# A change to a kernel

A Trainium2 kernel in raw Bass. Each change is traced through the code before it is run; then its result is given, and at the end why.

## The inputs

From the reference program:

~~~python
kernel_name = 'mk_seq_postln_d1_jaxref_r4_62a1d0'
~~~

The reference program's inputs, by name, type and shape:

~~~text
L0_attn_x: float32 [8, 512, 512]
L0_attn_in_proj_w: float32 [1536, 512]
L0_attn_in_proj_b: float32 [1536]
L0_attn_short_w: float32 [1536, 1, 3]
L0_attn_short_b: float32 [1536]
L0_attn_mlp_w0: float32 [64, 3]
L0_attn_mlp_b0: float32 [64]
L0_attn_sin_freq: float32 [1, 64]
L0_attn_mlp_w1: float32 [64, 64]
L0_attn_mlp_b1: float32 [64]
L0_attn_mlp_w2: float32 [64, 64]
L0_attn_mlp_b2: float32 [64]
L0_attn_mlp_w3: float32 [512, 64]
L0_attn_filter_bias: float32 [512]
L0_attn_out_proj_w: float32 [512, 512]
L0_attn_out_proj_b: float32 [512]
L0_ffn_wq_gate: int32 [1408, 512]
L0_ffn_s_gate: float32 [1408]
L0_ffn_wq_up: int32 [1408, 512]
L0_ffn_s_up: float32 [1408]
L0_ffn_wq_down: int32 [512, 1408]
L0_ffn_s_down: float32 [512]
~~~

## The kernel

This version passes the check below. Parts that the changes do not touch are left out, as marked.

~~~python
from contextlib import ExitStack
import concourse.bass as bass
from concourse import mybir
P = 128
NSEQ, L, D = 8, 512, 512
HID = 1408
TB = L // P
CB = D // P
HB = HID // P
TAPS = 3
ORDER = 64
HALVES = 2 * NSEQ
W = 2 * P
EPS = 1e-5
ZERO_POINT = 128.0
V, X1, X0 = 0, 1, 2
COLS = {V: 2, X1: 1, X0: 0}
MAGIC = 12582912.0
TWO_PI = 6.283185307179586
TWO_PI_HI = 6.28125
PI_BELOW = 3.1415925
LN1, LN2 = 0, 1
# ... lines 23 to 27 left out
ALU = mybir.AluOpType
ACT = mybir.ActivationFunctionType
NFLOAT, NCODE, CODE_SLOTS, TEMPS = 17, 35, 5, 4
def unit(n, beat):
    m, q = (n - 4, HB - 2 + beat) if beat < 2 else (n - 3, beat - 2)
    return (m, q) if 0 <= m < HALVES else None
def before(m, q):
    return (m, q - 1) if q else (m - 1, HB - 1)
PAIRS_OF_BEAT = [[(0, 0)], [(0, 1), (0, 2)], [(0, 3)], [(1, 1)], [(1, 2)], [(1, 3)], [(2, 2)], [(2, 3)], [(3, 3)], [], []]
PROJECTION_OF_BEAT = {1: (0, V), 2: (0, X1), 3: (1, V), 4: (1, X1), 5: (0, X0), 6: (1, X0)}
INVERSE_OF_BEAT = {2: 0, 5: 1, 8: 2}
SPECTRUM_OF_BEAT = {0: (0, 1), 3: (2,), 6: (3,)}
LAST = HALVES - 1
BY_DMA = range(1, HALVES - 3)
BY_SQUARES = range(2, NSEQ)
SQUARE = 32
# ... lines 44 to 62 left out
READER = {"ip": "conv", "iv": "y", "op": "ln1", "tv": "vsplit", "xt": "xsplit", "x2t": "x2split"}
def readers(products):
    steps = []
    for kind, *at in products:
        steps += [(READER[kind], *at)]
        if kind == "ip" and at[2] == X1:
            steps += [("v1", at[0], at[1])]
    return steps
# ... lines 71 to 154 left out
STAGE_OF_BEAT = {0: (2, 3), 1: (4, 5, 6), 2: (7, 8), 3: (9, 10), 4: (11, 12), 5: (13, 14), 6: (15, ), 7: (16, )}
SPEC_OF_BEAT = {(0, 6): 0, (0, 7): 1, (0, 8): 2, (1, 0): 3}
def setup_steps(n, beat):
    steps = []
    if n == 0:
        steps += {1: [("sin", 0), ("warm", 2, 2), ("net", 1), ("arg", 1)], 2: [("sin", 1), ("arg", 2)], 3: [("net", 2), ("sin", 2)],
                  4: [("kmm", d) for d in range(TB)]}.get(beat, [])
        steps += [("stage", k) for k in STAGE_OF_BEAT.get(beat, ())]
    if (n, beat) in SPEC_OF_BEAT:
        steps += [("spec", SPEC_OF_BEAT[n, beat], r) for r in range(2)]
    first, after = ((beat - 5, beat - 4), (6 + (3 * beat) // 2, 6 + (3 * beat + 3) // 2),
                    (22 + (3 * beat) // 2, 22 + (3 * beat + 3) // 2))[n] if n < 3 else (NCODE, NCODE)
    return steps + [("code", k) for k in range(max(first, 0), min(after, NCODE))]
FILLING = {
# ... lines 169 to 202 left out
    ("resid", 1, 1): [("conv", 3, 0, 2), ("iv", 2, 2)],
    ("conv", 3, 1, 2): [("gu", 0, 6)],
    ("dn", 0, 4): [("y", 2, 2)],
    ("acc", 2, 3, 3, 1): [("op", 1, 1), ("ln1", 1, 1)],
    ("silu", 0, 9): [("tv", 3, 1), ("dn", 0, 8)],
    ("acc", 3, 0, 0, 0): [("vsplit", 3, 1)],
    ("acc", 3, 0, 0, 1): [("gu", 0, 10)],
    ("hlo", 0, 9): [("ip", 4, 0, 0), ("dn", 0, 9), ("conv", 4, 0, 0)],
    ("iv", 2, 3): [("gu", 1, 0)],
    ("acc", 3, 0, 1, 1): [("ip", 4, 0, 1), ("silu", 1, 0), ("hhi", 1, 0)],
    ("hlo", 0, 10): [("hmul", 1, 0)],
    ("acc", 3, 0, 2, 1): [("gu", 1, 1), ("hlo", 1, 0)],
    ("iv", 3, 0): [("conv", 4, 0, 1)],
}
EMPTYING = {
    ("acc", 15, 0, 3, 1): [("ln2", 12, 0), ("x2add", 12, 0)],
    ("hlo", 13, 0): [("mul", 15, 1, 1, 0), ("acc", 15, 1, 1, 0), ("mul", 15, 1, 1, 1), ("acc", 15, 1, 1, 1)],
    ("z", 15, 0): [("gu", 13, 2)],
    ("silu", 13, 8): [("gu", 13, 9)],
    ("wdload", 14, 0): [("wdload", 14, 1)],
    ("ln2", 13, 1): [("stat", LN2, 13, 0)],
    ("hlo", 14, 1): [("gu", 14, 2)],
    ("silu", 14, 2): [("op", 15, 0)],
    ("hlo", 14, 10): [("gu", 15, 0)],
    ("gu", 15, 1): [("gu", 15, 2)],
    ("norm", LN2, 14): [("hlo", 15, 3)],
    ("hlo", 15, 5): [("hmul", 15, 6)],
    ("hhi", 15, 6): [("gu", 15, 7)],
    ("dn", 15, 5): [("dn", 15, 6), ("gu", 15, 8)],
    ("wdload", 15, 6): [("gu", 15, 9), ("dn", 15, 7)],
    ("hhi", 15, 8): [("gu", 15, 10)],
}
def moved(steps, follows):
    out, gone = [], {s for group in follows.values() for s in group}
    for s in steps:
        if s not in gone:
            out += [s, *follows.get(s, ())]
    assert len(out) == len(steps)
    return out
def program():
    steps = [("warm", 0, 8), ("xt", 0, 0), ("xt", 0, 1), ("xsplit", 0, 0), ("xsplit", 0, 1), ("stage", 0), ("xt", 0, 2),
             ("xt", 0, 3), ("xsplit", 0, 2), ("xsplit", 0, 3), ("stage", 1), ("net", 0), ("arg", 0), ("bias", ),
             ("warm", 1, 6)]
    for n in range(HALVES + 4):
        for beat in range(HB):
            now = beat_steps(n, beat)
            at = next((k for k, s in enumerate(now) if s[0] == "mul"), len(now)) if n in (1, 2) else len(now)
            steps += now[:at] + setup_steps(n, beat) + now[at:]
    return moved(steps, {**FILLING, **EMPTYING})
def count(steps, *kinds):
    return {s: k for k, s in enumerate(s for s in steps if s[0] in kinds)}
def build(nc, x, win, wout, wg, wu, wd, fwd, shifted, inv, decay, z_pos, w0, w1, w2, w3, net_cols, fbias,
          conv_w, conv_cols, gate_cols, up_cols, down_row, out_row, identity, out):
    ctx = ExitStack()
    with ctx:
        def sb(name, shape, dt):
            return ctx.enter_context(nc.sbuf_tensor(name, shape, dt))
        def sem(name):
            return ctx.enter_context(nc.semaphore(name))
# ... lines 262 to 266 left out
        win_hi, win_lo = (sb(f"win_{n}", [P, CB, 3 * D], F32R) for n in ("hi", "lo"))
        wout_hi, wout_lo = (sb(f"wout_{n}", [P, CB, D], F32R) for n in ("hi", "lo"))
        wg_sb, wu_sb = (sb(f"w{n}_sb", [P, CB, HID], BF16) for n in "gu")
        wd_sb = sb("wd_sb", [P, 3, D], F32R)
        fwd_hi, fwd_lo = (sb(f"fwd_{n}", [P, 2 * P], F32R) for n in ("hi", "lo"))
# ... lines 272 to 284 left out
        xT_hi, xT_lo = (sb(f"xT_{n}", [P, CB, L], F32R) for n in ("hi", "lo"))
# ... lines 286 to 288 left out
        vT_hi, vT_lo = (sb(f"vT_{n}", [P, TB, W], F32R) for n in ("hi", "lo"))
        acc = sb("acc", [P, TB, 2, W], F32)
        tmp = sb("tmp", [P, TEMPS, 2, W], F32)
        za_hi, za_lo = (sb(f"za_{n}", [P, 2, L], F32R) for n in ("hi", "lo"))
        zb_hi, zb_lo = (sb(f"zb_{n}", [P, 2, 2, P], F32R) for n in ("hi", "lo"))
        x2 = sb("x2", [P, TB, D], F32)
        x2T_hi, x2T_lo = (sb(f"x2T_{n}", [P, CB, L], F16) for n in ("hi", "lo"))
        hid = sb("hid", [P, 2, W], F32)
        parts = sb("parts", [P, 2, 2, D], F16)
        hid_hi, hid_lo = (sb(f"hid_{n}", [P, 2, W], F32R) for n in ("hi", "lo"))
# ... lines 299 to 301 left out
        gate_up = [ctx.enter_context(nc.psum_tensor(f"gate_up{n}", [P, 2, W], F32)) for n in range(2)]
        down = [ctx.enter_context(nc.psum_tensor(f"down{n}", [P, D], F32)) for n in range(2)]
        spectrum = [ctx.enter_context(nc.psum_tensor(f"spectrum{n}", [P, 2, W], F32)) for n in range(2)]
        bank = [ctx.enter_context(nc.psum_tensor(f"bank{n}", [P, D], F32)) for n in range(2)]
        wd_scratch = nc.dram_tensor("wd_scratch", (HID, D), F32).ap()
        ident_in, consts_in, taps_in, late_in, decay_in = (sem(f"{n}_in") for n in ("ident", "consts", "taps", "late", "decay"))
        w3_in, inv_in, parts_set, zeros_set, w_in = (sem(n) for n in ("w3_in", "inv_in", "parts_set", "zeros_set", "w_in"))
        staged = [sem(f"staged{n}") for n in range(4)]
        code_in = [sem(f"code_in{n}") for n in range(CODE_SLOTS)]
        wd_saved = [sem(f"wd_saved{n}") for n in range(CODE_SLOTS)]
        wd_in = [sem(f"wd_in{n}") for n in range(3)]
        x_in = [sem(f"x_in{n}") for n in range(TB)]
        res_in = [sem(f"res_in{n}") for n in range(TB)]
        stored = [sem(f"stored{n}") for n in range(TB)]
        stage_hi, stage_used, code_done = sem("stage_hi"), sem("stage_used"), sem("code_done")
        bias_step, half_set, table_set = sem("bias_step"), sem("half_set"), sem("table_set")
        net_mm, net_step, net_sin = sem("net_mm"), sem("net_step"), sem("net_sin")
        k_mm, k_done, filt_mm, filt_done = sem("k_mm"), sem("k_done"), sem("filt_mm"), sem("filt_done")
        bank_ready, spectrum_ready = sem("bank_ready"), sem("spectrum_ready")
        gate_up_ready, down_done = sem("gate_up_ready"), sem("down_done")
        bank_read, made_done = [sem(f"bank_read{n}") for n in range(4)], sem("made_done")
        temp_added = sem("temp_added")
        x_hi_done, x_lo_done, x_turned = sem("x_hi_done"), sem("x_lo_done"), sem("x_turned")
        tap2_done, tap1_done, v1_done = sem("tap2_done"), sem("tap1_done"), sem("v1_done")
        v_hi_done, z_hi_done, z_lo_done = sem("v_hi_done"), sem("z_hi_done"), sem("z_lo_done")
        res_biased, x2_hi_done, x2_lo_done = sem("res_biased"), sem("x2_hi_done"), sem("x2_lo_done")
        x2t_in = sem("x2t_in")
        half_down, tail_added, tail_normed = sem("half_down"), sem("tail_added"), sem("tail_normed")
        silu_done, h_done, h_hi_done, h_lo_done = sem("silu_done"), sem("h_done"), sem("h_hi_done"), sem("h_lo_done")
        ln_stat, ln_mean, ln_var, ln_rstd, ln_shift, ln_done = (
            [sem(f"ln{w}_{n}") for w in (1, 2)] for n in ("stat", "mean", "var", "rstd", "shift", "done"))
        def f32(ap):
            return ap.bitcast(F32)
        def flat(ap):
            return ap.rearrange("p a b -> p (a b)")
        def rows(kb):
            return slice(kb * P, (kb + 1) * P)
        floats = []
        for h in range(2):
            for t in (V, X1, X0):
                for c in range(2):
                    at0 = COLS[t] * D + h * W + c * P
                    cs = slice(at0, at0 + P)
                    src = win[:, cs].rearrange("(a p) c -> p a c", p=P)
# ... lines 346 to 348 left out
        for kb in range(CB):
            floats.append((wout[rows(kb), :], wout_hi[:, kb, :], wout_lo[:, kb, :]))
        def float_slot(k):
            src, hi, _ = floats[k]
            if len(src.shape) == 3:
                return x2[:, k % 4, :].rearrange("p (a c) -> p a c", a=CB)
            return x2[:, k % 4, :src.shape[-1]]
        codes, down_code = [], {}
        for a in range(0, HID, D):
# ... lines 358 to 361 left out
            for j in range(a // P, b // P):
                down_code[j] = len(codes)
                codes.append((wd[rows(j), :], D, None))
        code_slots = [flat(x2T_lo[:, 0:2, :].bitcast(F32)), flat(x2T_lo[:, 2:4, :].bitcast(F32)),
                      flat(x2T_hi[:, 2:4, :].bitcast(F32)), flat(hid[:, :, :]), flat(x2T_hi[:, 0:2, :].bitcast(F32))]
        saves_before = [[sum(codes[c][2] is None for c in range(n, k, CODE_SLOTS)) for k in range(NCODE + 1)]
                        for n in range(CODE_SLOTS)]
        assert len(floats) == NFLOAT and len(codes) == NCODE
        gate_codes = {0: down_code[0], 4: down_code[4], 8: down_code[8]}
        small_w = flat(hid[:, :, :])[:, :W].rearrange("p (a b) -> p a b", a=2)
        first_w = flat(hid[:3, :, :])[:, W:].rearrange("p (a b) -> p a b", a=2)
        fwd_shifted = cx0[:, 3, :].rearrange("p (a b) -> p a b", a=2)
        filter_k = acc[:, :, :, :].rearrange("p d r c -> p d (r c)")
        arg = tmp[:, 0, 0, :].rearrange("p (a b) -> p a b", a=2)
        turns = tmp[:, 1, 0, :].rearrange("p (a b) -> p a b", a=2)
        def half_of(k):
            return slice(k * ORDER, (k + 1) * ORDER)
        filter_banks = [down[0][:, :], down[1][:, :], flat(spectrum[0][:, :, :]), flat(spectrum[1][:, :, :])]
        wide_ring = [bank[0][:, :], bank[1][:, :], flat(gate_up[0][:, :, :]), flat(gate_up[1][:, :, :])]
        wide_uses = use["x2t", 0, 0]
        bank_index = [k % 4 if k < wide_uses else (k - wide_uses) % 2 for k in range(len(use))]
        def bank_of(k):
            return wide_ring[bank_index[k]]
        def last_use(index, k):
            return max((n for n in range(k) if bank_index[n] == index), default=None)
        def read_of(k):
            return bank_read[bank_index[k]], bank_index[:k + 1].count(bank_index[k])
        def row_tile(m, b):
            return (xstage if m >= HALVES - 2 else x2)[:, pair_block(m, b), :]
        def temp_of(step):
            return tmp[:, temp[step] % TEMPS, :, :]
        def z_of(n, i):
            if n % 2 == 0:
                return za_hi[:, :, rows(i)], za_lo[:, :, rows(i)]
            return zb_hi[:, i % 2, :, :], zb_lo[:, i % 2, :, :]
        def by_squares(s):
            return min(max(s - BY_SQUARES[0], 0), len(BY_SQUARES))
        def x_blocks(s):
            return TB * by_squares(s) + s - by_squares(s)
        def turned_block(kb):
            return xstage[:, kb - 1, :] if kb else turned[:, :]
        def by_dma(m):
            return min(max(m - BY_DMA[0], 0), len(BY_DMA))
        def pair_block(m, b):
            return 2 * (m % 2) + b
        block = ctx.enter_context(nc.Block())
        @block.sync
        def _(sp):
            def load_x(s, tb):
                if s - 1 in BY_SQUARES:
                    sp.wait_ge(x_lo_done, TB * by_squares(s - 1) + min(tb + 2, TB))
                elif s:
                    sp.wait_ge(bank_ready, use["xt", s - 1, tb] + 1)
                if s in BY_SQUARES:
                    for a in range(P // SQUARE):
                        at0 = tb * P + a * SQUARE
                        src = x[s * L:(s + 1) * L, at0:at0 + SQUARE].rearrange("(b j) i -> j b i", j=SQUARE)
                        dst = xstage[a * SQUARE:(a + 1) * SQUARE, tb, :].rearrange("j (b i) -> j b i", i=SQUARE)
                        sp.dma_start(dst, src).then_inc(x_in[tb], 16)
                else:
                    row = (s * TB + tb) * P
                    sp.dma_start(xstage[:, tb, :], x[row:row + P, :]).then_inc(x_in[tb], 16)
            def load_float(k):
                if k >= 4:
                    sp.wait_ge(stage_used, k - 3)
                sp.dma_start(float_slot(k), floats[k][0]).then_inc(staged[k % 4], 16)
            def load_code(k):
                src, cols, _ = codes[k]
                n = k % CODE_SLOTS
                if k == 3:
                    sp.wait_ge(net_mm, 3)
                elif k >= CODE_SLOTS and codes[k - CODE_SLOTS][2] is None:
                    sp.wait_ge(wd_saved[n], 16 * saves_before[n][k])
                elif k >= CODE_SLOTS:
                    sp.wait_ge(code_done, k - CODE_SLOTS + 1)
                sp.dma_start(code_slots[n][:, :cols].bitcast(I32), src).then_inc(code_in[n], 16)
            def save_down(k):
                j = next(j for j, c in down_code.items() if c == k)
                sp.wait_ge(code_done, k + 1)
                sp.dma_start(wd_scratch[rows(j), :], code_slots[k % CODE_SLOTS]).then_inc(wd_saved[k % CODE_SLOTS], 16)
            def load_down(index):
                j, n = index % HB, index % 3
                if index < HB:
                    slot = down_code[j] % CODE_SLOTS
                    sp.wait_ge(wd_saved[slot], 16 * saves_before[slot][down_code[j] + 1])
                if index >= 3:
                    sp.wait_ge(down_done, index - 2)
                sp.dma_start(f32(wd_sb[:, n, :]), wd_scratch[rows(j), :]).then_inc(wd_in[n], 16)
            sp.dma_start(ident[:, :], identity).then_inc(ident_in, 16)
            for tb in range(TB):
                load_x(0, tb)
            for k in range(4):
                load_float(k)
            sp.dma_start(taps[:, :, :], conv_w).then_inc(taps_in, 16)
            sp.dma_start(in_out_bias[:, :, :], conv_cols).then_inc(taps_in, 16)
            for k in range(2):
                sp.dma_start(out_bias[half_of(k), :], w3).then_inc(w3_in, 16)
            for d in range(TB):
                sp.dma_start(filter_k[:, d, :], decay[rows(d), :]).then_inc(decay_in, 16)
            sp.dma_start(flat(tmp[:1, 2, :, :]), fbias).then_inc(decay_in, 16)
            sp.dma_start(fwd_shifted[:, 0, :], fwd).then_inc(decay_in, 16)
            sp.dma_start(fwd_shifted[:, 1, :], shifted).then_inc(decay_in, 16)
            sp.dma_start(gate_scale[:, :], gate_cols).then_inc(late_in, 16)
# ... lines 465 to 477 left out
            for kind, *at in steps:
# ... lines 479 to 492 left out
                elif kind == "x2dma":
# ... lines 494 to 498 left out
                    if m >= 2:
                        sp.wait_ge(gate_up_ready, HB * (m - 1))
                    for part, dst, done in ((0, x2T_hi, x2_hi_done), (1, x2T_lo, x2_lo_done)):
                        for b in range(2):
                            sp.wait_ge(done, 2 * (m if part == 0 else by_dma(m)) + b + 1)
                            sp.dma_start_transpose(dst[:, :, rows(pair_block(m, b))], parts[:, b, part, :]).then_inc(x2t_in, 16)
                elif kind == "store":
                    m, b = at
# ... lines 507 to 509 left out
                    else:
                        sp.wait_ge(ln_done[LN2], 2 * m + b + 1)
                    row = (m // 2 * TB + tb) * P
                    sp.dma_start(out[row:row + P, :], row_tile(m, b)).then_inc(stored[tb], 16)
# ... lines 514 to 529 left out
        def _(act):
            A = nc.scalar.activation
# ... lines 532 to 542 left out
            for kind, *at in steps:
                if kind == "stage":
                    k, = at
                    act.wait_ge(staged[k % 4], 16 * (k // 4) + 16)
                    A(floats[k][1], float_slot(k), ACT.Copy).then_inc(stage_hi, 1)
                elif kind == "sin":
                    layer, = at
                    act.wait_ge(net_step, 6 * (layer + 1))
                    A(arg, arg, ACT.Sin).then_inc(net_sin, 1)
                elif kind == "spec":
                    d, r = at
                    act.wait_ge(filt_mm, 2 * d + r + 1)
                    A(filt[:, d, r, :], filter_banks[(2 * d + r) % 2], ACT.Copy).then_inc(filt_done, 1)
                elif kind == "code":
                    k, = at
                    _, cols, dst = codes[k]
                    slot = code_slots[k % CODE_SLOTS][:, :cols]
                    act.wait_ge(code_in[k % CODE_SLOTS], 16 * (k // CODE_SLOTS) + 16)
                    A(slot if dst is None else dst, slot.bitcast(I32), ACT.Copy, bias=-ZERO_POINT).then_inc(code_done, 1)
                elif kind == "xsplit":
                    s, tb = at
                    if s in BY_SQUARES:
                        act.wait_ge(x_turned, TB * by_squares(s) + tb + 1)
                        act.wait_ge(bank_ready, use["ip", 2 * s - 1, 1, X0] + 1)
                        A(xT_hi[:, tb, :], turned_block(tb), ACT.Copy).then_inc(x_hi_done, 1)
                    else:
                        k = use["xt", s, tb]
                        act.wait_ge(bank_ready, k + 1)
                        src = bank_of(k).rearrange("p (c t) -> p c t", c=CB)
                        A(xT_hi[:, :, rows(tb)], src, ACT.Copy).then_inc(x_hi_done, 1)
                elif kind == "conv":
                    n, c, t = at
# ... lines 575 to 588 left out
                    for a, b in ((0, 1), (1, 2), (2, L)):
                        last = A(dst[:, a:b], bank_of(k)[:, a:b], ACT.Identity, scale=taps[:, q, 2:3],
                                 bias=conv_bias[:, min(a, 2), q:q + 1])
                    last.then_inc(tap2_done, 1)
                elif kind == "vsplit":
                    n, jp = at
                    k = use["tv", n, jp]
                    act.wait_ge(bank_ready, k + 1)
                    if n > 0:
                        act.wait_ge(spectrum_ready, TB * (n - 1) + 2 * jp + 2)
                    A(flat(vT_hi[:, 2 * jp:2 * jp + 2, :]), bank_of(k), ACT.Copy).then_inc(v_hi_done, 1)
                elif kind == "z":
                    n, i = at
# ... lines 602 to 607 left out
                    elif h == 1 and s > 0:
                        act.wait_ge(bank_ready, use["op", 2 * s - 1, i] + 1)
                    A(z_of(n, i)[0], cx0[:, 2 * h:2 * h + 2, rows(i)], ACT.Copy).then_inc(z_hi_done, 1)
                elif kind == "norm":
                    w, m = at
# ... lines 613 to 616 left out
                elif kind == "x2split":
# ... lines 618 to 620 left out
                    if m >= 2:
                        act.wait_ge(gate_up_ready, HB * (m - 1))
                    elif m == 0:
                        for n in (2, 4):
                            act.wait_ge(wd_saved[n], 16 * saves_before[n][NCODE])
                    src = bank_of(k).rearrange("p (c t) -> p c t", c=CB)
                    A(x2T_hi[:, :, rows(pair_block(m, b))], src, ACT.Copy).then_inc(x2_hi_done, 1)
                elif kind == "x2part":
                    m, b = at
                    act.wait_ge(ln_done[LN1], 2 * m + b + 1)
                    if m > BY_DMA[0]:
                        act.wait_ge(x2t_in, 64 * by_dma(m))
                    A(parts[:, b, 0, :], row_tile(m, b), ACT.Copy).then_inc(x2_hi_done, 1)
                elif kind == "silu":
                    m, q = at
                    k = HB * m + q
                    act.wait_ge(gate_up_ready, k + 1)
                    if k == 0:
                        act.wait_ge(late_in, 64)
                        act.wait_ge(wd_saved[3], 16 * saves_before[3][NCODE])
                    if k >= 2:
                        act.wait_ge(h_lo_done, k - 1)
                    A(hid[:, k % 2, :], gate_up[k % 2][:, 0, :], ACT.Silu, scale=gate_scale[:, q:q + 1]).then_inc(silu_done, 1)
                elif kind == "hhi":
                    m, q = at
                    k = HB * m + q
                    act.wait_ge(h_done, k + 1)
                    if k >= 2:
                        act.wait_ge(down_done, k - 1)
                    A(hid_hi[:, k % 2, :], hid[:, k % 2, :], ACT.Copy).then_inc(h_hi_done, 1)
        @block.gpsimd
        def _(pool):
            G = nc.gpsimd
            G.memset(minus_half[:, :], -0.5).then_inc(half_set, 1)
            for kind, *at in steps:
                if kind == "stage":
                    k, = at
                    pool.wait_ge(stage_hi, k + 1)
                    _, hi, lo = floats[k]
                    G.tensor_tensor(lo, float_slot(k), f32(hi), ALU.subtract).then_inc(stage_used, 1)
                elif kind == "v1":
                    n, c = at
                    for which in (V, X1):
                        pool.wait_ge(*read_of(use["ip", n, c, which]))
                    G.tensor_tensor(cv[:, c, :], cv[:, c, :], cx1[:, :], ALU.mult).then_inc(v1_done, 1)
                elif kind == "acc":
                    n, j, i, part = at
                    first, second = ("mul", n, j, i, 0), ("mul", n, j, i, 1)
                    if part == 0 and j:
                        pool.wait_ge(made_done, made[first] + 1)
                        pool.wait_ge(temp_added, temp["mul", n, j - 1, i, 1] + 1)
                        G.tensor_tensor(acc[:, i, :, :], acc[:, i, :, :], temp_of(first), ALU.add).then_inc(temp_added, 1)
                    elif part:
                        pool.wait_ge(made_done, made[second] + 1)
                        if j:
                            pool.wait_ge(temp_added, temp[first] + 1)
                        t = temp_of(second)
                        G.tensor_tensor(acc[:, i, 0, :], acc[:, i, 0, :], t[:, 1, :], ALU.subtract)
                        G.tensor_tensor(acc[:, i, 1, :], acc[:, i, 1, :], t[:, 0, :], ALU.add).then_inc(temp_added, 1)
                elif kind == "z":
                    n, i = at
                    h = n % 2
                    hi, lo = z_of(n, i)
                    pool.wait_ge(z_hi_done, TB * n + i + 1)
                    G.tensor_tensor(lo, cx0[:, 2 * h:2 * h + 2, rows(i)], f32(hi), ALU.subtract).then_inc(z_lo_done, 1)
                elif kind == "resid":
                    m, b = at
                    tb = pair_block(m, b)
                    if m >= HALVES - 2:
                        pool.wait_ge(x_in[tb], 16 * x_blocks(NSEQ) + 16)
                    else:
                        pool.wait_ge(res_in[tb], 16 * (m // 2 + 1))
                    if m == 0:
                        pool.wait_ge(late_in, 64)
                    G.tensor_tensor(row_tile(m, b), row_tile(m, b), out_bias[:, :], ALU.add).then_inc(res_biased, 1)
                elif kind == "x2add" and tuple(at) != (LAST, 1):
                    m, b = at
                    pool.wait_ge(made_done, made["ln2", m, b] + 1)
                    G.tensor_tensor(row_tile(m, b), row_tile(m, b), flat(temp_of(("ln2", m, b))), ALU.add).then_inc(temp_added, 1)
                elif kind == "var":
                    w, m = at
                    pool.wait_ge(ln_var[w], m + 1)
                    pool.wait_ge(ln_done[w], 2 * m)
                    G.tensor_tensor(rstd[:, w, :], var_eps[:, w, :], minus_half[:, :], ALU.pow).then_inc(ln_rstd[w], 1)
        @block.vector
        def _(dve):
            Vv = nc.vector
            TT, STT, TS = Vv.tensor_tensor, Vv.scalar_tensor_tensor, Vv.tensor_scalar
            Vv.memset(parts[:, 0, 0, :], 0.0).then_inc(parts_set, 1)
            Vv.memset(flat(hid[:, :, :]), 0.0).then_inc(zeros_set, 1)
            for kind, *at in steps:
                if kind == "bias":
                    dve.wait_ge(taps_in, 32)
                    done = 0
                    for row, tap, base in ((0, 2, in_out_bias[:, 1, :]), (1, 1, conv_bias[:, 0, :]), (2, 0, conv_bias[:, 1, :])):
                        TT(conv_bias[:, row, :], in_out_bias[:, 0, :], taps[:, :, tap], ALU.mult).then_inc(bias_step, 1)
                        dve.wait_ge(bias_step, done + 1)
                        TT(conv_bias[:, row, :], conv_bias[:, row, :], base, ALU.add).then_inc(bias_step, 1)
                        dve.wait_ge(bias_step, done + 2)
                        done += 2
# ... lines 721 to 747 left out
                elif kind == "kmm":
                    d, = at
                    dve.wait_ge(k_mm, d + 1)
                    if d == 0:
                        dve.wait_ge(decay_in, 16 * (TB + 3))
                    TT(filter_k[:, d, :], filter_banks[d], filter_k[:, d, :], ALU.mult).then_inc(k_done, 1)
                    if d == TB - 1:
                        dve.wait_ge(k_done, 1)
                        TT(filter_k[:1, 0, :], filter_k[:1, 0, :], flat(tmp[:1, 2, :, :]), ALU.add).then_inc(k_done, 1)
                elif kind == "xsplit":
                    s, tb = at
                    dve.wait_ge(x_hi_done, TB * s + tb + 1)
                    if s in BY_SQUARES:
                        TT(xT_lo[:, tb, :], turned_block(tb), f32(xT_hi[:, tb, :]), ALU.subtract).then_inc(x_lo_done, 1)
                        continue
                    k = use["xt", s, tb]
                    src = bank_of(k).rearrange("p (c t) -> p c t", c=CB)
                    TT(xT_lo[:, :, rows(tb)], src, f32(xT_hi[:, :, rows(tb)]), ALU.subtract).then_inc(bank_read[bank_index[k]], 1)
                elif kind == "conv":
                    n, c, t = at
# ... lines 768 to 778 left out
                elif kind == "vsplit":
# ... lines 780 to 782 left out
                    TT(flat(vT_lo[:, 2 * jp:2 * jp + 2, :]), bank_of(k), f32(flat(vT_hi[:, 2 * jp:2 * jp + 2, :])),
                       ALU.subtract).then_inc(bank_read[bank_index[k]], 1)
                elif kind == "mul":
                    n, j, i, part = at
# ... lines 787 to 799 left out
                    k_part = filt[:, i - j, part:part + 1, h * W:(h + 1) * W].to_broadcast([P, 2, W])
                    TT(dst, spectrum[j % 2][:, :, :], k_part, ALU.mult).then_inc(made_done, 1)
                elif kind == "y":
                    n, i = at
# ... lines 804 to 806 left out
                    dve.wait_ge(*read_of(use["ip", n, 1, X0]))
                    y = cx0[:, 2 * h:2 * h + 2, rows(i)]
                    sums = bank_of(k)[:, :W].rearrange("p (c t) -> p c t", c=2)
                    TT(y, sums, y, ALU.mult).then_inc(bank_read[bank_index[k]], 1)
                elif kind == "ln1":
                    m, b = at
                    k = use["op", m, b]
                    dve.wait_ge(bank_ready, k + 1)
                    dve.wait_ge(res_biased, 2 * m + b + 1)
                    TT(row_tile(m, b), bank_of(k), row_tile(m, b), ALU.add).then_inc(bank_read[bank_index[k]], 1)
                elif kind == "ln2":
                    m, b = at
                    if (m, b) == (LAST, 0):
                        dve.wait_ge(half_down, 1)
                    else:
                        dve.wait_ge(down_done, HB * (m + 1))
                    if m == 0:
                        dve.wait_ge(late_in, 64)
                    step = ("ln2", m, b)
                    dve.wait_ge(temp_added, temp[step] - TEMPS + 1)
                    TT(flat(temp_of(step)), down[b][:, :], down_scale[:, :], ALU.mult).then_inc(made_done, 1)
                elif kind == "x2add" and tuple(at) == (LAST, 1):
                    m, b = at
                    dve.wait_ge(made_done, made["ln2", m, b] + 1)
                    TT(row_tile(m, b), row_tile(m, b), flat(temp_of(("ln2", m, b))), ALU.add).then_inc(tail_added, 1)
                elif kind == "stat":
                    w, m, b = at
                    if w == LN1:
                        dve.wait_ge(*read_of(use["op", m, b]))
                    elif (m, b) == (LAST, 1):
                        dve.wait_ge(tail_added, 1)
                    else:
                        dve.wait_ge(temp_added, temp["ln2", m, b] + 1)
                    Vv.bn_stats(stats[:, w, b, :], row_tile(m, b)).then_inc(ln_stat[w], 1)
                elif kind == "var":
                    w, m = at
                    for b in range(2):
                        dve.wait_ge(ln_stat[w], 2 * m + b + 1)
                        Vv.bn_aggr(moments[:, w, b, :], stats[:, w, b, :]).then_inc(ln_mean[w], 1)
                    dve.wait_ge(ln_mean[w], 2 * m + 2)
                    TS(var_eps[:, w, :], moments[:, w, :, 1], EPS, None, ALU.add).then_inc(ln_var[w], 1)
                elif kind == "norm":
                    w, m = at
                    dve.wait_ge(ln_rstd[w], m + 1)
                    STT(out=shift[:, w, :], in0=moments[:, w, :, 0], scalar=-1.0, in1=rstd[:, w, :],
                        op0=ALU.mult, op1=ALU.mult).then_inc(ln_shift[w], 1)
                    if (w, m) == (LN2, LAST):
                        dve.wait_ge(ln_shift[w], m + 1)
                        TS(row_tile(m, 1), row_tile(m, 1), rstd[:, w, 1:2], shift[:, w, 1:2], ALU.mult, ALU.add)\
                            .then_inc(tail_normed, 1)
                elif kind == "x2split":
# ... lines 858 to 864 left out
                    src = bank_of(k).rearrange("p (c t) -> p c t", c=CB)
                    ts = rows(pair_block(m, b))
                    TT(x2T_lo[:, :, ts], src, x2T_hi[:, :, ts], ALU.subtract).then_inc(bank_read[bank_index[k]], 1)
                elif kind == "x2part":
                    m, b = at
                    dve.wait_ge(x2_hi_done, 2 * m + b + 1)
                    TT(parts[:, b, 1, :], row_tile(m, b), parts[:, b, 0, :], ALU.subtract).then_inc(x2_lo_done, 1)
                elif kind == "hmul":
                    m, q = at
                    k = HB * m + q
                    dve.wait_ge(silu_done, k + 1)
                    if k == 0:
                        dve.wait_ge(late_in, 64)
                    STT(out=hid[:, k % 2, :], in0=gate_up[k % 2][:, 1, :], scalar=up_scale[:, q:q + 1], in1=hid[:, k % 2, :],
                        op0=ALU.mult, op1=ALU.mult).then_inc(h_done, 1)
                elif kind == "hlo":
                    m, q = at
                    k = HB * m + q
                    dve.wait_ge(h_hi_done, k + 1)
                    TT(hid_lo[:, k % 2, :], hid[:, k % 2, :], f32(hid_hi[:, k % 2, :]), ALU.subtract).then_inc(h_lo_done, 1)
        @block.tensor
        def _(pe):
            mm = nc.tensor.matmul
            def three(out_ap, terms):
                last, n = None, len(terms)
                for k, (ah, al, bh, bl) in enumerate(terms):
                    mm(out_ap, ah, bh, start=k == 0, stop=False)
                    mm(out_ap, ah, bl, start=False, stop=False)
                    last = mm(out_ap, al, bh, start=False, stop=k == n - 1)
                return last
            def free_bank(k):
                last = last_use(bank_index[k], k)
                if last is not None:
                    pe.wait_ge(*read_of(last))
                return bank_of(k)
            for kind, *at in steps:
                if kind == "warm":
                    place, number = at
                    if place == 0:
                        pe.wait_ge(parts_set, 1)
                    elif steps.index((kind, *at)) > steps.index(("spec", TB - 1, 1)):
                        pe.wait_ge(filt_done, 2 * TB)
                    for _ in range(number):
                        mm(down[1][:, :], parts[:, 0, 0, :P], parts[:, 0, 0, :], start=True, stop=True)
                elif kind == "net":
                    layer, = at
                    if layer == 0:
                        pe.wait_ge(consts_in, 80)
                        for k in range(2):
                            last = mm(filter_banks[0][:, :W], first_w[:, k, :], down_scale[:3, k * W:(k + 1) * W],
                                      start=k == 0, stop=k == 1)
                    else:
                        pe.wait_ge(net_sin, layer)
                        pe.wait_ge(w_in, 64)
                        last = mm(filter_banks[0][:, :W], small_w[:, layer - 1, :], flat(arg), start=True, stop=True)
                    last.then_inc(net_mm, 1)
                elif kind == "kmm":
                    d, = at
                    if d == 0:
                        pe.wait_ge(net_sin, 3)
                        pe.wait_ge(w3_in, 32)
                    mm(filter_banks[d], arg[half_of(d // 2), d % 2, :], out_bias[half_of(d // 2), :], start=True, stop=True).then_inc(k_mm, 1)
                elif kind == "spec":
                    d, r = at
# ... lines 929 to 935 left out
                    if d:
                        last = mm(dst, fwd_shifted[:, 1, cs], filter_k[:, d - 1, :], start=False, stop=True)
                    last.then_inc(filt_mm, 1)
                elif kind == "ip":
                    n, c, t = at
# ... lines 941 to 953 left out
                elif kind == "xt":
# ... lines 955 to 960 left out
                    for c in range(CB):
                        last = nc.tensor.transpose(dst[:, rows(c)], xstage[:, tb, rows(c)], ident[:, :])
                    last.then_inc(bank_ready, 1)
                elif kind == "tv":
                    n, jp = at
# ... lines 966 to 968 left out
                    for j in range(2):
                        for c in range(2):
                            last = nc.tensor.transpose(dst[:, (2 * j + c) * P:(2 * j + c + 1) * P], cv[:, c, rows(2 * jp + j)],
                                                       ident[:, :])
                    last.then_inc(bank_ready, 1)
                elif kind == "fw":
                    n, j = at
# ... lines 976 to 982 left out
                    for r in range(2):
                        last = three(spectrum[k % 2][:, r, :], [(fwd_hi[:, rows(r)], fwd_lo[:, rows(r)], vT_hi[:, j, :],
                                                                 vT_lo[:, j, :])])
                    last.then_inc(spectrum_ready, 1)
                elif kind == "iv":
                    n, i = at
# ... lines 989 to 993 left out
                    for c in range(2):
                        for r in range(2):
                            last = mm(dst[:, rows(c)], acc[:, i, r, rows(c)], inv_sb[:, r, :], start=r == 0, stop=r == 1)
                    last.then_inc(bank_ready, 1)
                elif kind == "op":
                    m, b = at
# ... lines 1000 to 1010 left out
                elif kind == "x2t":
# ... lines 1012 to 1015 left out
                    for c in range(CB):
                        last = nc.tensor.transpose(dst[:, rows(c)], row_tile(m, b)[:, rows(c)], ident[:, :])
                    last.then_inc(bank_ready, 1)
                elif kind == "gu":
                    m, q = at
                    k = HB * m + q
                    if q == 0 and m in BY_DMA:
                        pe.wait_ge(x2t_in, 64 * by_dma(m + 1))
# ... lines 1024 to 1027 left out
                    if k >= 2:
                        pe.wait_ge(h_done, k - 1)
                    else:
                        pe.wait_ge(*read_of(last_use(2 + k, wide_uses)))
                    ts = slice((m % 2) * W, (m % 2 + 1) * W)
                    for part, w in enumerate((wg_sb, wu_sb)):
                        dst = gate_up[k % 2][:, part, :]
                        for kb in range(CB):
                            mm(dst, w[:, kb, rows(q)], x2T_hi[:, kb, ts], start=kb == 0, stop=False)
                            last = mm(dst, w[:, kb, rows(q)], x2T_lo[:, kb, ts], start=False, stop=kb == CB - 1)
                    last.then_inc(gate_up_ready, 1)
                elif kind == "dn":
                    m, q = at
                    k = HB * m + q
                    pe.wait_ge(h_lo_done, k + 1)
                    pe.wait_ge(wd_in[k % 3], 16 * (k // 3) + 16)
                    if q == 0 and m > 0:
                        pe.wait_ge(made_done, made["ln2", m - 1, 1] + 1)
                    for b in range(2):
                        mm(down[b][:, :], hid_hi[:, k % 2, rows(b)], wd_sb[:, k % 3, :], start=q == 0, stop=False)
                        last = mm(down[b][:, :], hid_lo[:, k % 2, rows(b)], wd_sb[:, k % 3, :], start=False, stop=q == HB - 1)
                        if (m, q, b) == (LAST, HB - 1, 0):
                            last.then_inc(half_down, 1)
                    last.then_inc(down_done, 1)
def shape_constants():
    import numpy as np
    t = np.arange(P)[:, None]
    odd = (2 * np.arange(P)[None, :] + 1)
    angle = np.pi * t * odd / (2 * P)
    cos, sin = np.cos(angle), np.sin(angle)
    sign = np.where(np.arange(P) % 2 == 0, 1.0, -1.0)[None, :]
    fwd = np.concatenate([cos, -sin], axis=1)
    shifted = np.concatenate([sign * sin, sign * cos], axis=1)
    inv = np.concatenate([cos.T / P, -sin.T / P], axis=1)
    pos = np.linspace(0.0, 1.0, L)
    w = 2.0 * np.pi * np.arange(L) / L
    z_pos = np.stack([pos, np.cos(1e-4 * w), -np.sin(1e-4 * w)])
    deltas = np.abs(np.linspace(np.log(0.01) / 1.5, np.log(0.01) / 0.3, D))
    decay = np.exp(-pos[:, None] * deltas[None, :])
    return {k: np.ascontiguousarray(v, dtype=np.float32) for k, v in
            dict(fwd=fwd, shifted=shifted, inv=inv, decay=decay, z_pos=z_pos, identity=np.eye(P)).items()}
def layouts(inputs):
    import numpy as np
    a = {k.removeprefix("L0_"): np.asarray(v) for k, v in inputs.items()}
    def columns(v, n):
        return v.reshape(n, P).T
    out = {
        "x": a["attn_x"].reshape(NSEQ * L, D),
        "win": a["attn_in_proj_w"].T, "wout": a["attn_out_proj_w"].T,
        "wg": a["ffn_wq_gate"].T, "wu": a["ffn_wq_up"].T, "wd": a["ffn_wq_down"].T,
        "w0": a["attn_mlp_w0"].T, "w1": a["attn_mlp_w1"].T, "w2": a["attn_mlp_w2"].T, "w3": a["attn_mlp_w3"].T,
        "net_cols": np.stack([a["attn_mlp_b0"], a["attn_mlp_b1"], a["attn_mlp_b2"], a["attn_sin_freq"][0]], axis=1),
# ... lines 1080 to 1086 left out
ORDER_OF_ARGUMENTS = ["x", "win", "wout", "wg", "wu", "wd", "fwd", "shifted", "inv", "decay", "z_pos", "w0", "w1", "w2",
                      "w3", "net_cols", "fbias", "conv_w", "conv_cols", "gate_cols", "up_cols", "down_row", "out_row",
                      "identity"]
def kernel(**inputs):
    import concourse.bacc as _bacc
    from concourse import mybir as _mybir
    from concourse.bass_utils import run_bass_kernel_spmd as _run
    arrays = {**shape_constants(), **layouts(inputs)}
    nc = _bacc.Bacc("TRN2", target_bir_lowering=False, num_devices=1, dynamic_dma_scratch_size=1024)
    args = [nc.dram_tensor(f"in_{n}", arrays[n].shape, _mybir.dt.from_np(arrays[n].dtype), kind="ExternalInput").ap()
            for n in ORDER_OF_ARGUMENTS]
    out = nc.dram_tensor("out", (NSEQ * L, D), _mybir.dt.float32, kind="ExternalOutput").ap()
    build(nc, *args, out)
    r = _run(nc, [{f"in_{n}": arrays[n] for n in ORDER_OF_ARGUMENTS}], core_ids=[0])
    return r.results[0]["out"].reshape(NSEQ, L, D)
~~~

## The check

Each version is built for the chip and then run in the instruction-level simulator with its race detector on. The run must end, and the outputs must be finite and agree with the reference within bounds. A version can fail by a data race, a semaphore race, a deadlock, NaN or inf, wrong values, a read of memory that it has not written, or a refusal by the build. The simulator fills memory that was never written with NaN and refuses most reads of bytes that still belong to an earlier tile. The race detector takes semaphore waits and drains, with what follows from them, as order. Queue order serves between TensorE's matmuls and transposes, except in the row-tile case below; on another engine it does not order a compute instruction's write after an earlier compute instruction's read, whatever the distance. It also counts as data races, when nothing orders them, two engines on one PSUM bank and 32-partition quadrant, reads included; two matmuls from different row tiles of one tiling mode into one bank and quadrant; and two Pool instructions in which different Q7 cores both read or both write the same 16 partitions, the cores being counted from each operand's start partition. A wait on an engine's compute instruction covers its earlier compute instructions. Most reads of SBUF or PSUM bytes last written under another tensor's name are refused, padding included.

## Change 1, to the kernel above

~~~diff
--- before.py
+++ after.py
@@ -229,8 +229,8 @@
     ("hlo", 15, 5): [("hmul", 15, 6)],
     ("hhi", 15, 6): [("gu", 15, 7)],
     ("dn", 15, 5): [("dn", 15, 6), ("gu", 15, 8)],
-    ("wdload", 15, 6): [("gu", 15, 9), ("dn", 15, 7)],
-    ("hhi", 15, 8): [("gu", 15, 10)],
+    ("wdload", 15, 6): [("gu", 15, 9), ("gu", 15, 10), ("dn", 15, 7)],
+    ("ln2", 15, 1): [("stat", LN2, 15, 0)],
 }
 def moved(steps, follows):
     out, gone = [], {s for group in follows.values() for s in group}
@@ -327,6 +327,7 @@
         res_biased, x2_hi_done, x2_lo_done = sem("res_biased"), sem("x2_hi_done"), sem("x2_lo_done")
         x2t_in = sem("x2t_in")
         half_down, tail_added, tail_normed = sem("half_down"), sem("tail_added"), sem("tail_normed")
+        last_wd_in = sem("last_wd_in")
         silu_done, h_done, h_hi_done, h_lo_done = sem("silu_done"), sem("h_done"), sem("h_hi_done"), sem("h_lo_done")
         ln_stat, ln_mean, ln_var, ln_rstd, ln_shift, ln_done = (
             [sem(f"ln{w}_{n}") for w in (1, 2)] for n in ("stat", "mean", "var", "rstd", "shift", "done"))
@@ -390,6 +391,14 @@
             return (xstage if m >= HALVES - 2 else x2)[:, pair_block(m, b), :]
         def temp_of(step):
             return tmp[:, temp[step] % TEMPS, :, :]
+        def at_end(m, q):
+            return m == LAST and q >= HB - 2
+        def split_of(m, q):
+            if at_end(m, q):
+                return xT_hi[:, q - HB + 2, :W], xT_lo[:, q - HB + 2, :W]
+            return hid_hi[:, (HB * m + q) % 2, :], hid_lo[:, (HB * m + q) % 2, :]
+        def wd_of(m, q):
+            return xT_lo[:, 2, :] if (m, q) == (LAST, HB - 1) else wd_sb[:, (HB * m + q) % 3, :]
         def z_of(n, i):
             if n % 2 == 0:
                 return za_hi[:, :, rows(i)], za_lo[:, :, rows(i)]
@@ -444,6 +453,10 @@
                 if index < HB:
                     slot = down_code[j] % CODE_SLOTS
                     sp.wait_ge(wd_saved[slot], 16 * saves_before[slot][down_code[j] + 1])
+                if (index // HB, j) == (LAST, HB - 1):
+                    sp.wait_ge(gate_up_ready, HB * LAST)
+                    sp.dma_start(f32(wd_of(LAST, j)), wd_scratch[rows(j), :]).then_inc(last_wd_in, 16)
+                    return
                 if index >= 3:
                     sp.wait_ge(down_done, index - 2)
                 sp.dma_start(f32(wd_sb[:, n, :]), wd_scratch[rows(j), :]).then_inc(wd_in[n], 16)
@@ -645,9 +658,9 @@
                     m, q = at
                     k = HB * m + q
                     act.wait_ge(h_done, k + 1)
-                    if k >= 2:
+                    if k >= 2 and not at_end(m, q):
                         act.wait_ge(down_done, k - 1)
-                    A(hid_hi[:, k % 2, :], hid[:, k % 2, :], ACT.Copy).then_inc(h_hi_done, 1)
+                    A(split_of(m, q)[0], hid[:, k % 2, :], ACT.Copy).then_inc(h_hi_done, 1)
         @block.gpsimd
         def _(pool):
             G = nc.gpsimd
@@ -693,7 +706,7 @@
                     if m == 0:
                         pool.wait_ge(late_in, 64)
                     G.tensor_tensor(row_tile(m, b), row_tile(m, b), out_bias[:, :], ALU.add).then_inc(res_biased, 1)
-                elif kind == "x2add" and tuple(at) != (LAST, 1):
+                elif kind == "x2add" and at[0] != LAST:
                     m, b = at
                     pool.wait_ge(made_done, made["ln2", m, b] + 1)
                     G.tensor_tensor(row_tile(m, b), row_tile(m, b), flat(temp_of(("ln2", m, b))), ALU.add).then_inc(temp_added, 1)
@@ -825,7 +838,7 @@
                     step = ("ln2", m, b)
                     dve.wait_ge(temp_added, temp[step] - TEMPS + 1)
                     TT(flat(temp_of(step)), down[b][:, :], down_scale[:, :], ALU.mult).then_inc(made_done, 1)
-                elif kind == "x2add" and tuple(at) == (LAST, 1):
+                elif kind == "x2add" and at[0] == LAST:
                     m, b = at
                     dve.wait_ge(made_done, made["ln2", m, b] + 1)
                     TT(row_tile(m, b), row_tile(m, b), flat(temp_of(("ln2", m, b))), ALU.add).then_inc(tail_added, 1)
@@ -833,8 +846,8 @@
                     w, m, b = at
                     if w == LN1:
                         dve.wait_ge(*read_of(use["op", m, b]))
-                    elif (m, b) == (LAST, 1):
-                        dve.wait_ge(tail_added, 1)
+                    elif m == LAST:
+                        dve.wait_ge(tail_added, b + 1)
                     else:
                         dve.wait_ge(temp_added, temp["ln2", m, b] + 1)
                     Vv.bn_stats(stats[:, w, b, :], row_tile(m, b)).then_inc(ln_stat[w], 1)
@@ -881,7 +894,8 @@
                     m, q = at
                     k = HB * m + q
                     dve.wait_ge(h_hi_done, k + 1)
-                    TT(hid_lo[:, k % 2, :], hid[:, k % 2, :], f32(hid_hi[:, k % 2, :]), ALU.subtract).then_inc(h_lo_done, 1)
+                    hi, lo = split_of(m, q)
+                    TT(lo, hid[:, k % 2, :], f32(hi), ALU.subtract).then_inc(h_lo_done, 1)
         @block.tensor
         def _(pe):
             mm = nc.tensor.matmul
@@ -1040,13 +1054,21 @@
                     m, q = at
                     k = HB * m + q
                     pe.wait_ge(h_lo_done, k + 1)
-                    pe.wait_ge(wd_in[k % 3], 16 * (k // 3) + 16)
+                    if (m, q) == (LAST, HB - 1):
+                        pe.wait_ge(last_wd_in, 16)
+                    else:
+                        pe.wait_ge(wd_in[k % 3], 16 * (k // 3) + 16)
                     if q == 0 and m > 0:
                         pe.wait_ge(made_done, made["ln2", m - 1, 1] + 1)
-                    for b in range(2):
-                        mm(down[b][:, :], hid_hi[:, k % 2, rows(b)], wd_sb[:, k % 3, :], start=q == 0, stop=False)
-                        last = mm(down[b][:, :], hid_lo[:, k % 2, rows(b)], wd_sb[:, k % 3, :], start=False, stop=q == HB - 1)
-                        if (m, q, b) == (LAST, HB - 1, 0):
+                    order = [(q, 0), (q, 1)]
+                    if m == LAST and q >= HB - 2:
+                        order = [(q, 0)] if q == HB - 2 else [(q, 0), (q - 1, 1), (q, 1)]
+                    for qq, b in order:
+                        hi, lo = split_of(m, qq)
+                        wd = wd_of(m, qq)
+                        mm(down[b][:, :], hi[:, rows(b)], wd, start=qq == 0, stop=False)
+                        last = mm(down[b][:, :], lo[:, rows(b)], wd, start=False, stop=qq == HB - 1)
+                        if (m, qq, b) == (LAST, HB - 1, 0):
                             last.then_inc(half_down, 1)
                     last.then_inc(down_done, 1)
 def shape_constants():
~~~

### Trace

1. The diff, hunk by hunk.
   - `EMPTYING`: `gu 15 10` moves from after `hhi 15 8` to right after `gu 15 9`, ahead of `dn 15 7`. `stat LN2 15 0` moves behind `ln2 15 1`.
   - New semaphore `last_wd_in`.
   - Helpers `at_end`, `split_of`, `wd_of`: the last two hidden splits go to `xT_hi`/`xT_lo[:, 0 or 1, :W]`, and the last down weights to `xT_lo[:, 2, :]`.
   - `load_down`: index 175 waits on `gate_up_ready` and increments `last_wd_in`.
   - `hhi`: no `down_done` wait for q = 9, 10; new destination.
   - Pool `x2add` skips both halves of m = 15. DVE takes both and increments `tail_added`; `stat` waits `b + 1`.
   - `hlo`: new destinations.
   - `dn`: new wait for q = 10, and the b = 1 half of q = 9 is deferred into `dn 15 10`.

2. Numbers: HB = 11, LAST = 15, so q = 8, 9, 10 of the last unit have k = 173, 174, 175. `xT_*` is `[P, 4, 512]` F32R, so `[:, 0, :256]` is `[P, 256]` like `hid_hi[:, k % 2, :]`, and `xT_lo[:, 2, :]` is `[P, 512]` like a `wd_sb` slot. Rows 0 and 1 hold splits and row 2 of `xT_lo` holds weights, so the new regions do not overlap. No SBUF is added. Semaphores number 94 in the printed declarations with the new one; the Trainium skill gives 256 per core.

3. `gu 15 10` ahead of `dn 15 7`: can PE block on something that needs `dn 15 7`? `pe.wait_ge(h_done, k - 1)` asks for 174, which is hmul of k = 173. That needs `silu_done` 174, hence `gate_up_ready` 174 (`gu 15 8`, placed after `dn 15 6` by the `("dn", 15, 5)` entry) and `h_lo_done` 172 (k = 171). Ahead of it on ACT stands at most hhi of k = 172, waiting `down_done` 171, that is dn of q = 5. hlo of k = 172 rests on that hhi. hhi of k = 173 would need 172, dn of q = 6, and it follows hmul 173 anyway. Weight load 174 waits `down_done` 172, again q = 6. Nothing in that chain reaches q = 7, provided PE reaches `wdload 15 6` with q = 5 and 6 already issued. The order in `beat_steps` is left out; the earlier schedule put `dn 15 7` at the same anchor.

4. Does that gu overwrite live PSUM? k = 175 uses `gate_up[1]`, last holding k = 173. `h_done` 174 means hmul 173 has read it, after silu 173 read it. The other bank, `gate_up[0]`, holds 174 and is not written by this instruction. The bank is free.

5. `xT` reuse: are the projections finished with it? Its PE readers are `ip` of n up to 15. The entry `("hlo", 0, 9): [("ip", 4, 0, 0), ...]` puts ip of n at about loop n, since `hlo 0 9` belongs to n = 4, beat 0. `gu 14 10` belongs to loop 18 by `unit`. The DMA of weights waits `gate_up_ready` 165, that is `gu 14 10`, and the Trainium skill states that matmuls start and complete in program order, so every ip is done. The xsplit writes of `xT` came before those ips, so they are covered through the same wait.

6. The ACT write of `xT_hi[:, 0, :256]` follows `act.wait_ge(h_done, k + 1)`, 175. hmul 174 followed silu 174, which followed `gate_up_ready` 175; PE's ips lie behind that. DVE's own xsplit reads of `xT_hi` precede hmul on DVE, and a wait on hmul covers them. DVE's write of `xT_lo[:, 0, :256]` waits `h_hi_done`, with the same history. Both closed by the `h_done` wait; the dropped `down_done` wait guarded `hid_hi`, which k = 174 and 175 no longer write.

7. `hid` itself: silu 175 writes `hid[:, 1, :]` after `h_lo_done` 174 (k = 173), and silu 174 writes `hid[:, 0, :]` after 173 (k = 172). hlo still reads `hid` and increments in order. Unchanged.

8. Weight loads. `175 // 11 == 15` and j = 10, so the branch is taken once. `wd_in[1]` loses its final 16; was it awaited? `dn` q = 10 was its only waiter and now waits `last_wd_in` 16, met by one DMA. Load 174 goes to slot 0 after `down_done` 172 (k = 171, the slot's previous user). The wait of 165 on SP cannot hold it longer than load 174's 172 does if loads are issued in index order. `wd_scratch` was saved before the first pass, awaited on SP. The DMA writes under the name `xT_lo` through `f32(...)`, as `wd_sb` is loaded.

9. `dn` q = 9 issues only b = 0 and increments `down_done` to 175. `dn` q = 10 issues (10, 0), (9, 1), (10, 1), then increments to 176. Does any slot needed by the late (9, 1) get overwritten? Its weights lie in `wd_sb[:, 0, :]`, next due for index 177, which does not exist; its splits lie in row 0 of `xT`, which k = 175 does not touch. The waiters for 175 would be a hhi of k = 176 or a load 177, neither present.
   Accumulation: down[0] takes q = 0..10, down[1] takes 0..8, then 9, 10. `start` is only at qq = 0, `stop` only at 10, and each pair appears once. The sums are complete. `half_down` fires on the lo matmul of (10, 0), after all of down[0].

10. `ln2 15 0` then reads down[0] while PE writes down[1], separate full-bank tensors. `ln2 15 1` waits `down_done` 176. No collision.

11. `x2add 15 0` on DVE: `temp_added` ends one short of before. With T the temp index of `ln2 15 1`, its wait is T − 3, and adds up to T − 2 still increment, giving T − 1. Only `stat` of m < LAST waits on later values. The row tile's earlier ACT write (norm of LN1) and PE transposes lie behind `half_down`, since PE's gu of m = 15 needs them; Pool no longer touches this tile after resid, which ln1 awaited. The temp is read after `made_done` is awaited.

12. Does the moved `stat LN2 15 0`, which waits `tail_added` 1, come after `x2add 15 0` on DVE? If `beat_steps` placed `x2add 15 0` after `ln2 15 1`, DVE would stop for ever. Those lines are left out. The printed entry `[("ln2", 12, 0), ("x2add", 12, 0)]` keeps a half's pair together, and moving `stat LN2 13 0` behind `ln2 13 1` fits ln2, x2add and stat going half by half. The printed evidence points to ln2 0, x2add 0, ln2 1, stat 0, x2add 1, stat 1, with `tail_added` going 1, then 2 as the stats ask. `ln_stat` then reaches 31 for b = 0 and 32 for b = 1, matching `2 * m + b + 1`.

13. Weighing: no fault is found in the printed lines. The riskiest new access is the unguarded hidden split and weight load into `xT`, closed by `h_done` and `gate_up_ready` 165, both behind the last ip. The residual doubt is the unseen position of `x2add 15 0`, which would give a hang. The forecast is a pass.

Verdict before the run: it passes the check (chance of passing: 84 in 100).

### Result

The version passed the check.

## Why change 1 passed

A near version failed with a semaphore race:

~~~text
SemaphoreRace: PE (I-14684) waits for semaphore $125 wd_in1 >= 928, which can be met by SP (I-910) (incremented it to 928) and also by SP (I-916) (incremented it to 944): on hardware the wait may pass after either.
~~~

From that version to this one:

~~~diff
--- before.py
+++ after.py
@@ -328,4 +328,5 @@
         x2t_in = sem("x2t_in")
         half_down, tail_added, tail_normed = sem("half_down"), sem("tail_added"), sem("tail_normed")
+        last_wd_in = sem("last_wd_in")
         silu_done, h_done, h_hi_done, h_lo_done = sem("silu_done"), sem("h_done"), sem("h_hi_done"), sem("h_lo_done")
         ln_stat, ln_mean, ln_var, ln_rstd, ln_shift, ln_done = (
@@ -455,7 +456,9 @@
                 if (index // HB, j) == (LAST, HB - 1):
                     sp.wait_ge(gate_up_ready, HB * LAST)
-                elif index >= 3:
+                    sp.dma_start(f32(wd_of(LAST, j)), wd_scratch[rows(j), :]).then_inc(last_wd_in, 16)
+                    return
+                if index >= 3:
                     sp.wait_ge(down_done, index - 2)
-                sp.dma_start(f32(wd_of(index // HB, j)), wd_scratch[rows(j), :]).then_inc(wd_in[n], 16)
+                sp.dma_start(f32(wd_sb[:, n, :]), wd_scratch[rows(j), :]).then_inc(wd_in[n], 16)
             sp.dma_start(ident[:, :], identity).then_inc(ident_in, 16)
             for tb in range(TB):
@@ -1052,5 +1055,8 @@
                     k = HB * m + q
                     pe.wait_ge(h_lo_done, k + 1)
-                    pe.wait_ge(wd_in[k % 3], 16 * (k // 3) + 16)
+                    if (m, q) == (LAST, HB - 1):
+                        pe.wait_ge(last_wd_in, 16)
+                    else:
+                        pe.wait_ge(wd_in[k % 3], 16 * (k // 3) + 16)
                     if q == 0 and m > 0:
                         pe.wait_ge(made_done, made["ln2", m - 1, 1] + 1)
~~~

The easiest place to break was the early last weight load. `sp.wait_ge(gate_up_ready, HB * LAST)` waits for 165 and replaces `down_done` 173, so the load no longer waits until `dn 15 7` (k = 172) is over.

In the near version this load still incremented `wd_in[n]`, with 175 % 3 = 1. `dn 15 7` waits for 16 * 57 + 16 = 928 on `wd_in[1]`, the value in the message. Load 172 brings the semaphore to 928 and load 175 to 944. The message names the pair I-910 and I-916; that these are loads 172 and 175 is worked out from the values. With nothing ordering load 175 after that wait or after load 172's increments, either could satisfy it.

The deciding rule is in the message, and the Trainium skill's DMA page gives the chip reason: completions of two DMAs in flight on one semaphore can fill one count, so each in-flight buffer needs its own.

Here `.then_inc(last_wd_in, 16)` with `return` gives the load its own semaphore, and `pe.wait_ge(last_wd_in, 16)` is met by that one DMA only. In the kernel before the change, `sp.wait_ge(down_done, index - 2)`, 173 for index 175, kept load 175 behind `dn 15 7`.

The bytes are safe too: `gate_up_ready` 165 lies behind the last `ip`, likely, as that order is partly left out.

The trace in hindsight. The forecast was right. Step 8 decided it: it saw one DMA and one waiter on `last_wd_in`. It did not ask which earlier `wd_in[1]` wait the early load could have met, so the reason for the separate semaphore went unstated.

Step 2 is false in "Semaphores number 94": the printed declarations give 95 with `last_wd_in`.

Steps 3 and 12 rested on left-out lines of `beat_steps`, and step 5 on the unseen place of the last `ip`. The pass settles the doubt of step 12: DVE does not stop at `tail_added`.

To carry over. When a DMA load is issued earlier by dropping its wait on a consumer, list the waits still open on the semaphore it increments. If an earlier load's wait on it does not count this load and can still be pending, and the load is not ordered after the increments that this wait counts, order it so or give the load a semaphore of its own.
